# A change to a kernel

A Trainium2 kernel in raw Bass. Each change is traced through the code before it is run; then its result is given, and at the end why.

## The inputs

From the reference program:

~~~python
kernel_name = 'mk_gnn_resnorm_d2_gnn_r16_a52e92'
~~~

The reference program's inputs, by name, type and shape:

~~~text
x: float32 [3125, 256]
src: int32 [103125]
dst: int32 [103125]
edge_weight: float32 [103125]
L0_gnn_W1: float32 [256, 256]
L0_gnn_b1: float32 [256]
L0_gnn_W2: float32 [256, 256]
L0_gnn_b2: float32 [256]
L1_gnn_Wl1: float32 [256, 256]
L1_gnn_Wr1: float32 [256, 256]
L1_gnn_att1: float32 [4, 64]
L1_gnn_b1: float32 [256]
L1_gnn_Wl2: float32 [256, 256]
L1_gnn_Wr2: float32 [256, 256]
L1_gnn_att2: float32 [1, 256]
L1_gnn_b2: float32 [256]
~~~

## The kernel

This version passes the check below. Parts that the changes do not touch are left out, as marked.

~~~python
from contextlib import ExitStack
import numpy as np
import concourse.bass as bass
from concourse import mybir
from concourse.alu_op_type import AluOpType as ALU
ACT = mybir.ActivationFunctionType
AX = mybir.AxisListType
F32 = mybir.dt.float32
F32R = mybir.dt.float32r
BF16 = mybir.dt.bfloat16
I32 = mybir.dt.int32
TN = 125
CH = 256
GR = 5
GPT = TN // GR
BLK = 32
ROW = 256
KP = 17
# ... lines 19 to 32 stand in the diff
    def raised(self, by):
        self.value += by
        return (self, self.value)
class Queues:
    def __init__(self, sem):
        self.lists = {n: [] for n in ("sync", "tensor", "vector", "scalar", "gpsimd")}
        self.done = {n: Counter(sem(f"{n}_done")) for n in ("tensor", "vector", "scalar", "gpsimd")}
    def put(self, engine, fn, after=(), counter=None, by=1):
        token = counter.raised(by) if counter else None
        self.lists[engine].append((fn, [a for a in after if a], counter, by))
        return token
    def pe(self, fn, after=(), last=False):
        return self.put("tensor", fn, after, self.done["tensor"] if last else None)
    def dve(self, fn, after=()):
        return self.put("vector", fn, after, self.done["vector"])
    def act(self, fn, after=()):
        return self.put("scalar", fn, after, self.done["scalar"])
    def pool(self, fn, after=()):
        return self.put("gpsimd", fn, after, self.done["gpsimd"])
    def dma(self, counter, out, in_, after=(), engine="sync"):
        return self.put(engine, lambda e: e.dma_start(out, in_), after, counter, 16)
    def emit(self, engine, e):
        seen = {}
        for fn, after, counter, by in self.lists[engine]:
            for c, value in after:
                if seen.get(c, 0) < value:
                    e.wait_ge(c.handle, value)
                    seen[c] = value
# ... lines 61 to 67 left out
def reach(E, N):
    degree = max(E / N, 1.0)
# ... lines 70 to 73 left out
        for half in range(2):
# ... lines 75 to 88 left out
    NJ = NT // 5
    p = np.arange(128, dtype=np.float32)[:, None]
    R = 5 * KP
# ... lines 92 to 108 left out
    sh, order = np.zeros((128, R), np.float32), np.zeros((128, R), np.float32)
# ... lines 110 to 116 left out
    s2, hm = np.zeros((128, 2 * KP), np.float32), np.zeros((128, 4), np.float32)
# ... lines 118 to 133 left out
    return np.ascontiguousarray(np.concatenate(list(parts.values()), axis=1).astype(np.float32)), where
def gnn_program(nc, A, NT, E, where):
    NJ = NT // 5
    N = NT * TN
    R = 5 * KP
    NROW = NT * KP
    NB = A["first"].shape[1]
    CW = A["dsort"].shape[1] - 1
    NP = NT * KP
    SC = NT * TN
# ... lines 144 to 147 left out
    Q = Queues(sem)
    cnt = lambda name: Counter(sem(name))
# ... lines 150 to 157 left out
    PS = [ctx.enter_context(nc.psum_tensor(f"bank{i}", [128, 512], F32)) for i in range(8)]
    CON = sb("con", [128, A["const"].shape[1]])
    K = lambda name, p=128: CON[0:p, where[name][0]:where[name][1]]
    IOTA = K("iota")[:, 0:TN + 1]
    IDN = K("ident")
# ... lines 163 to 174 left out
    LAST = sb("last", [128, NJ, 2, R])
# ... lines 176 to 181 left out
    t_con = Q.dma(d_con, CON[:], A["const"])
    def loaded(counter, out, in_, after=(), engine="sync"):
        return Q.dma(counter, out, in_, after, engine)
    gcn = ExitStack()
    sg = lambda name, shape, dt=F32: gcn.enter_context(nc.sbuf_tensor(name, shape, dt))
    HP = [sg(f"hp{i}", [TN, NT, CH]) for i in range(2)]
    RING = sg("ring", [128, NRING, SC])
    FLD = sg("fld", [128, NJ, 2, 3, TN])
    early = HP[1][:].rearrange("p t c -> p (t c)")
    GSD = early[:, 0:2 * ROW * NJ].bitcast(I32).rearrange("p (j c) -> p j c", j=NJ)
    GEW = early[:, 2 * ROW * NJ:3 * ROW * NJ].rearrange("p (j c) -> p j c", j=NJ)
    TSD = early[0:R, 3 * ROW * NJ:5 * ROW * NJ].bitcast(I32).rearrange("p (j c) -> p j c", j=NJ)
    XST = [sg(f"xst{i}", [TN, CH]) for i in range(3)]
    OHW = 12
    OHS = sg("ohs", [128, OHW, 2, TN + 1])
    W1S = sg("w1s", [128, 2, CH])
    CNT = sg("cnt", [TN, NJ])
    CNB = sg("cnb", [TN, NJ])
    STF = sg("stf", [TN, NJ])
    STI = sg("sti", [TN, NJ], I32)
    IXF = sg("ixf", [R, NJ])
    IXI = sg("ixi", [R, NJ], I32)
    GF = [sg(f"gf{i}", [TN, ROW]) for i in range(6)]
    KS = [[sg(f"ks{i}_{j}", [TN, ROW]) for i in range(3)] for j in range(2)]
    DEG = sg("deg", [TN, NJ, GR])
    VAL = sg("val", [TN, NJ])
    DGR = sg("dgr", [NT, TN])
    DG = [sg(f"dg{i}", [TN, NT]) for i in range(3)]
    HT = [sg(f"ht{i}", [128, 2, TN]) for i in range(2)]
    ZB = [sg(f"zb{i}", [TN, CH]) for i in range(4)]
    XL = [sg(f"xl{i}", [TN, CH + 4]) for i in range(2)]
    SMALL = [sg(f"small{i}", [TN, 16]) for i in range(2)]
    XRS = [sg(f"xrs{i}", [TN, 2 * CH]) for i in range(2)]
    PF = [XRS[i // 2][0:R, (i % 2) * CH:(i % 2 + 1) * CH] for i in range(4)] + [sg(f"pf{i}", [R, ROW]) for i in range(4, 7)]
    PB = sg("pb", [R, ROW], BF16)
    PM = sg("pm", [R, 772], BF16)
    LF = sg("lf", [R, NJ, ROW])
    FL = [sg(f"fl{i}", [R, NJ]) for i in range(5)]
    CS = sg("cs", [R, NJ, 2])
    CSB = sg("csb", [4, NROW, 2])
    VALT = sg("valt", [R, 2 * NJ])
    CSP = sg("csp", [R, NJ, 2])
    STAT = sg("stat", [128, 4])
    SUMS = sg("sums", [1, 8])
    DSI = RING[:, 1, SC - CW - 1:SC].bitcast(I32)
# ... lines 227 to 300 stand in the diff
    t_w2 = loaded(d_w2, W2S[:], A["W2"].rearrange("(k p) n -> p k n", p=128))
    for l in range(2):
        loaded(d_wl, WL[l][:, :, 0:CH], A[f"Wl{l + 1}"].rearrange("(k p) n -> p k n", p=128))
        t_wl = loaded(d_wl, WR[l][:, :, 0:CH], A[f"Wr{l + 1}"].rearrange("(k p) n -> p k n", p=128))
        loaded(d_at, ATB[l][:], A[f"att{l + 1}"].broadcast_to([128, CH]))
        t_at = loaded(d_at, ATC[l][:], A[f"att{l + 1}c"])
    t_fld = [None] * NJ
    t_deg = [None] * NJ
    t_ksfree = [None, None]
# ... lines 310 to 328 stand in the diff
        for r in range(GR):
            t_deg[j] = Q.dve(lambda e, r=r: e.scalar_tensor_tensor(GF[2][:] if r % 2 else GF[3][:], drel[:], float(r), eww[:], op0=ALU.is_equal, op1=ALU.mult, accum_out=DEG[:, j, r:r + 1]), [t6, t_deg[j]])
        t_fields.append(t_deg[j])
# ... lines 332 to 340 stand in the diff
    ROWS_AT = [LG + 2 * jj for jj in range(NJ)]
    build_banks = (0, 1, 2)
    t_bank = [None] * 3
    t_oh = [None] * OHW
    ring_free = [[] for _ in range(NRING)]
    t_at_tile = [None] * NT
    quart = [(q * 4, min(4, GPT - q * 4)) for q in range((GPT + 3) // 4)]
    slot_no = [0]
    bank_no = [0]
    d_ad = [cnt(f"d_ad{i}") for i in range(NRING)]
    def build_quartet(t, q):
        g0, ng = quart[q]
        bk = bank_no[0] % 3
        bank_no[0] += 1
        bank = PS[build_banks[bk]]
        for gi in range(ng):
            g = t * GPT + g0 + gi
            j, p = g // TN, g % TN
            for half in range(2):
                o = slot_no[0] % OHW
                slot_no[0] += 1
                put = Q.pool if half and (t not in ROWS_AT or q < 3) else Q.dve
                t1 = put(lambda e, j=j, p=p, half=half, o=o: e.tensor_scalar(OHS[:, o, 0, :], IOTA, FLD[:, j, half, 0, p:p + 1], None, op0=ALU.is_equal), [t_fld[j], t_oh[o], t_uns])
                t2 = Q.dve(lambda e, j=j, p=p, half=half, o=o: e.tensor_scalar(OHS[:, o, 1, :], IOTA, FLD[:, j, half, 1, p:p + 1], FLD[:, j, half, 2, p:p + 1], op0=ALU.is_equal, op1=ALU.mult), [t_fld[j], t_oh[o], t_uns])
                tm = Q.pe(lambda e, gi=gi, half=half, o=o, bank=bank: e.matmul(bank[0:TN, gi * TN:(gi + 1) * TN], OHS[:, o, 0, 0:TN], OHS[:, o, 1, 0:TN], start=(half == 0), stop=(half == 1)), [t1, t2, t_bank[bk]], last=True)
                t_oh[o] = tm
# ... lines 367 to 373 stand in the diff
    def apply_part(t, s0, s1, layer, acc, first_after):
        bank = PS[3 + acc]
        tm = None
        for s in range(s0, s1):
            tm = Q.pe(lambda e, s=s: e.matmul(bank[0:TN, 0:CH], RING[0:TN, t % NRING, s * TN:(s + 1) * TN], HP[layer][:, s, :], start=(s == 0), stop=(s == NT - 1)), [t_hp[layer][s]] + first_after, last=(s == NT - 1))
        return tm
    t_z = [None] * 4
    t_ht = [None, None]
    t_pt = [None]
    t_pm = [None]
    def post1_vec(t, tm, acc):
        z, h = ZB[0], ZB[1]
        t1 = Q.dve(lambda e: e.tensor_tensor(z[:], PS[3 + acc][0:TN, 0:CH], HP[0][:, t, :], op=ALU.add), [tm, t_z[0]])
        t_acc[acc] = t1
        t2 = Q.dve(lambda e: e.scalar_tensor_tensor(z[:], z[:], DIS[:, t:t + 1], BB[0][:], op0=ALU.mult, op1=ALU.add), [t1, t_b])
        t3 = Q.dve(lambda e: e.scalar_tensor_tensor(h[:], z[:], 0.01, z[:], op0=ALU.mult, op1=ALU.max), [t2, t_z[1]])
        t_z[0] = t3
        return t3
    def transposes(src, t_src, k):
        for c in range(2):
            tp = Q.pe(lambda e, c=c: e.matmul(PS[5][:, c * TN:(c + 1) * TN], src[:, c * 128:(c + 1) * 128], IDN[0:TN, 0:TN], start=True, stop=True, is_transpose=True), [t_src, t_pt[0]], last=(c == 1))
        te = Q.act(lambda e: e.activation(HT[k][:], PS[5][:, 0:2 * TN].rearrange("p (k n) -> p k n", k=2), ACT.Copy), [tp, t_ht[k]])
        t_pt[0] = te
        return tp, te
    def post1_mm(t, te, k):
        for c in range(2):
            tm = Q.pe(lambda e, c=c: e.matmul(PS[6][0:TN, 0:CH], HT[k][:, c, :], W2S[:, c, :], start=(c == 0), stop=(c == 1)), [te, t_w2, t_pm[0]], last=(c == 1))
        t_ht[k] = tm
        tv = Q.act(lambda e: e.activation(HP[1][:, t, :], PS[6][0:TN, 0:CH], ACT.Copy, scale=DIS[:, t:t + 1]), [tm] + early_read)
        t_pm[0] = tv
        t_hp[1][t] = tv
    def dis_chain():
        d_deg = cnt("d_deg")
        tw = Q.dma(d_deg, DEGD.rearrange("(j p r) -> p j r", j=NJ, p=TN), DEG[:], list(t_deg))
        tr = Q.dma(d_deg, DGR[:], DEGD.rearrange("(t n) -> t n", t=NT), [tw])
        tp = Q.pe(lambda e: e.matmul(PS[7][0:TN, 0:NT], DGR[:], IDN[0:NT, 0:NT], start=True, stop=True, is_transpose=True), [tr, t_fldfree[0]], last=True)
        t1 = Q.dve(lambda e: e.tensor_scalar(DG[0][:], PS[7][0:TN, 0:NT], 1.0, None, op0=ALU.add), [tp])
        t_fldfree[0] = t1
        t2 = Q.dve(lambda e: e.tensor_scalar(DG[1][:], DG[0][:], 0.0, None, op0=ALU.is_gt), [t1])
        t3 = Q.dve(lambda e: e.tensor_tensor(DG[2][:], DG[0][:], DG[1][:], op=ALU.mult), [t2])
        t4 = Q.dve(lambda e: e.scalar_tensor_tensor(DG[0][:], DG[1][:], -1.0, DG[2][:], op0=ALU.mult, op1=ALU.add), [t3])
        t5 = Q.dve(lambda e: e.tensor_scalar(DG[2][:], DG[0][:], 1.0, None, op0=ALU.add), [t4])
        t6 = Q.act(lambda e: e.activation(DG[0][:], DG[2][:], ACT.Sqrt), [t5])
        t7 = Q.dve(lambda e: e.reciprocal(DG[2][:], DG[0][:]), [t6])
        t8 = Q.dve(lambda e: e.tensor_tensor(DIS[:], DG[2][:], DG[1][:], op=ALU.mult), [t7])
        for t in range(NT):
            t_hp[0][t] = Q.act(lambda e, t=t: e.activation(HP[0][:, t, :], HP[0][:, t, :], ACT.Copy, scale=DIS[:, t:t + 1]), [t8, t_raw[t]])
# ... lines 421 to 424 left out
    def rows_of_tiles(jj):
        src, dst = TSD[:, jj, 0:ROW], TSD[:, jj, ROW:2 * ROW]
        df, sf, dl, eq, p1, p2, ge = (x[:, :] for x in PF)
        a = t_pfree[0] + [t_pad]
        t1 = Q.pool(lambda e: e.tensor_copy(df, dst), [t_tsd[jj]] + a)
        t2 = Q.pool(lambda e: e.tensor_copy(sf, src), a)
        t3 = Q.pool(lambda e: e.tensor_scalar(dl, df, K("v125", R)[:, jj:jj + 1], None, op0=ALU.subtract), [t1, t_con])
        t4 = Q.pool(lambda e: e.tensor_tensor(ge[:, 0:ROW - 1], df[:, 1:ROW], df[:, 0:ROW - 1], op=ALU.subtract))
        t5 = Q.pool(lambda e: e.tensor_scalar(p1, df, df[:, 0:1], BIG, op0=ALU.is_equal, op1=ALU.mult))
        t6 = Q.pool(lambda e: e.tensor_scalar(p2, df, df[:, ROW - 1:ROW], BIG, op0=ALU.is_equal, op1=ALU.mult))
        t7 = Q.pool(lambda e: e.tensor_scalar(PB[:], dl, K("win", R), None, op0=ALU.subtract), [t3])
        t8 = Q.pool(lambda e: e.tensor_scalar(eq[:, 0:ROW - 1], ge[:, 0:ROW - 1], 0.0, BIG, op0=ALU.is_equal, op1=ALU.mult), [t4])
# ... lines 437 to 442 left out
        for half in range(2):
# ... lines 444 to 447 left out
        for half in range(2):
# ... lines 449 to 451 left out
        for half in range(2):
# ... lines 453 to 457 left out
        t_fldfree[0] = te2
# ... lines 459 to 461 left out
    def chains_of_rows():
        tp = Q.pe(lambda e: e.matmul(PS[7][0:R, 0:NJ], K("sh85", R), FL[0][:], start=True, stop=True), [t_row[-1], t_fldfree[0]], last=True)
        t1 = Q.dve(lambda e: e.tensor_scalar(FL[2][:], PS[7][0:R, 0:NJ], K("k16", R), None, op0=ALU.add), [tp])
        t2 = Q.dve(lambda e: e.tensor_tensor(FL[3][:], FL[0][:], FL[1][:], op=ALU.is_equal))
        t3 = Q.dve(lambda e: e.tensor_tensor(FL[4][:], FL[2][:], FL[1][:], op=ALU.is_equal), [t1])
        t4 = Q.dve(lambda e: e.tensor_scalar(CS[:, :, 0], FL[3][:], 1.0, BIG, op0=ALU.subtract, op1=ALU.mult), [t2])
        t5 = Q.dve(lambda e: e.tensor_scalar(CS[:, :, 1], FL[4][:], 1.0, BIG, op0=ALU.subtract, op1=ALU.mult), [t3])
        t6 = Q.dve(lambda e: e.tensor_scalar(LF[:, :, ROW - 1], FL[4][:], -1.0, 1.0, op0=ALU.mult, op1=ALU.add), [t3])
        d_cs = cnt("d_cs")
        tq = Q.pe(lambda e: e.matmul(PS[7][0:R, 0:2 * NJ], K("order", R), CS[:].rearrange("p j c -> p (j c)"), start=True, stop=True), [t4, t5, t1], last=True)
        t5b = Q.dve(lambda e: e.tensor_copy(CSP[:].rearrange("p j c -> p (j c)"), PS[7][0:R, 0:2 * NJ]), [tq])
        tw = Q.dma(d_cs, CSD.rearrange("j p c -> p j c"), CSP[:], [t5b])
        tr = Q.dma(d_cs, CSB[:].rearrange("p n c -> p (n c)"), CSD.rearrange("(o j) p c -> o (j p c)", o=1).broadcast_to([4, 2 * NROW]), [tw])
        t_fldfree[0] = t5b
        for jj in range(NJ):
            for half in range(2):
                tq = Q.pe(lambda e, jj=jj, half=half: e.matmul(PS[7][:, half * R:(half + 1) * R], LF[:, jj, half * 128:(half + 1) * 128], IDN[0:R, 0:R], start=True, stop=True, is_transpose=True), [t6, t_fldfree[0]], last=(half == 1))
            t_fldfree[0] = Q.dve(lambda e, jj=jj: e.tensor_copy(LAST[:, jj, :, :], PS[7][:, 0:2 * R].rearrange("p (h n) -> p h n", h=2)), [tq])
        t7 = Q.dve(lambda e: e.memset(CRF[:, 0:1], -BIG))
        t8 = Q.dve(lambda e: e.tensor_copy(CRF[:, 1:1 + NROW], CSB[:, :, 1]), [tr])
        t9 = Q.dve(lambda e: e.tensor_tensor(ARV[:], CSB[:, :, 0], CSB[:, :, 1], op=ALU.add), [tr])
        t10 = Q.dve(lambda e: e.tensor_tensor(AFW[:], CSB[:, :, 0], CRF[:, 0:NROW], op=ALU.add), [t7, t8])
        return t10
    def verdict():
        t1 = Q.dve(lambda e: e.tensor_reduce(STAT[0:TN, 0:1], VAL[:], axis=AX.X, op=ALU.add), [t_fields[-1], t_stat])
        t2 = Q.dve(lambda e: e.tensor_reduce(STAT[0:R, 1:2], VALT[:], axis=AX.X, op=ALU.add), t_pfree[1])
        tp = Q.pe(lambda e: e.matmul(PS[7][0:1, 0:3], K("ones"), STAT[:, 0:3], start=True, stop=True), [t1, t2, t_uns, t_fldfree[0]], last=True)
        t3 = Q.dve(lambda e: e.tensor_scalar(SUMS[:, 0:2], PS[7][0:1, 0:2], float(E), None, op0=ALU.not_equal), [tp])
        t4 = Q.dve(lambda e: e.tensor_scalar(SUMS[:, 2:3], PS[7][0:1, 2:3], 0.0, None, op0=ALU.not_equal))
        t5 = Q.dve(lambda e: e.tensor_reduce(SUMS[:, 4:5], SUMS[:, 0:3], axis=AX.X, op=ALU.max), [t3, t4])
        t_fldfree[0] = t4
        return Q.dve(lambda e: e.tensor_copy(FLAG[:, 0:1], SUMS[:, 4:5]), [t5])
    def attention_weights():
        prev = []
        for l in range(2):
            H = HS[l]
            t0 = Q.dve(lambda e, l=l: e.memset(AZ[l][:], 0.0))
            for half in range(2):
                if H == 1:
                    t = Q.dve(lambda e, l=l, half=half: e.tensor_scalar(AZ[l][:, half, 4:5], ATC[l][:, half:half + 1], 0.4, None, op0=ALU.mult), [t0, t_at])
                else:
                    t = Q.dve(lambda e, l=l, half=half: e.tensor_scalar(AZ[l][:, half, 4 + 10 * half:4 + 10 * half + 6:5], K("mb"), ATC[l][:, half:half + 1], 0.4, op0=ALU.mult, op1=ALU.mult), [t0, t_at, t_con])
            for W in (WL[l], WR[l]):
                at = ATB[l][:].unsqueeze(1).broadcast_to([128, 2, CH])
                t1 = Q.dve(lambda e, W=W, at=at: e.tensor_tensor(ATW[0][:], W[:, :, 0:CH], at, op=ALU.mult), [t_wl, t_at] + prev)
                t2 = Q.dve(lambda e, H=H: e.tensor_reduce(ATR[:, :, 0:H], ATW[0][:].rearrange("p k (h c) -> p k h c", h=H), axis=AX.X, op=ALU.add), [t1] + prev)
                t3 = Q.dve(lambda e, W=W, H=H: e.tensor_scalar(W[:, :, CH:CH + H], ATR[:, :, 0:H], 0.6, None, op0=ALU.mult), [t2])
                prev = [t3]
            t4 = Q.dve(lambda e, l=l: e.tensor_scalar(ATB[l][:], ATB[l][:], 0.4, None, op0=ALU.mult), prev)
            prev = [t4, t]
        return prev
# ... lines 513 to 525 stand in the diff
    parts = [round(i * NT / len(quart)) for i in range(len(quart) + 1)]
    for it in range(NT + LG + 2):
        ta = it - LG
# ... lines 529 to 534 stand in the diff
                t_z[1], t_te = transposes(ZB[1], t_h, ta % 2)
            if q == 5 and ta - 1 in last1:
                post1_mm(ta - 1, t_te, ta % 2)
            if 0 <= ta < NT:
                tm = apply_part(ta, parts[q], parts[q + 1], 0, ta % 2, [t_at_tile[ta], t_acc[ta % 2]])
        if it < NT:
            r = it % NRING
            stored[r] = Q.dma(d_ad[r], AD[it], RING[0:TN, r, :], [t_at_tile[it]])
# ... lines 543 to 555 stand in the diff
            columns_of_tiles(ROWS_AT.index(it - 1), *rows)
        if it == ROWS_AT[-1] + 2:
            early_read.append(t_row[-1])
            t_chain = chains_of_rows()
            t_flag = verdict()
    order = list(range(NT - NRING, NT)) + list(range(NT - NRING))
    slot = {t: t % NRING for t in order[:NRING]}
    for i in range(NRING, NT):
        slot[order[i]] = slot[order[i - NRING]]
    t_in = {t: t_at_tile[t] for t in order[:NRING]}
# ... lines 566 to 572 stand in the diff
    t_xro = [{}, {}]
    t_xl, t_xrs = [None, None], [None, None]
    def norm(y, t_y, yc, out, sm, t_sum, free, sq):
        t1 = Q.dve(lambda e: e.tensor_scalar(sm[:, 1:2], sm[:, 0:1], -1.0 / CH, None, op0=ALU.mult), [t_sum])
        t2 = Q.dve(lambda e: e.tensor_scalar(yc, y, sm[:, 1:2], None, op0=ALU.add), [t1, t_y])
        t3 = Q.act(lambda e: e.activation(sq, yc, ACT.Square, accum_out=sm[:, 2:3]), [t2])
        t4 = Q.dve(lambda e: e.tensor_scalar(sm[:, 3:4], sm[:, 2:3], 1.0 / CH, EPS, op0=ALU.mult, op1=ALU.add), [t3])
        t5 = Q.act(lambda e: e.activation(sm[:, 4:5], sm[:, 3:4], ACT.Sqrt), [t4])
        t6 = Q.dve(lambda e: e.reciprocal(sm[:, 5:6], sm[:, 4:5]), [t5])
        return Q.dve(lambda e: e.tensor_scalar(out, yc, sm[:, 5:6], None, op0=ALU.mult), [t6] + free)
    def post2_vec(i, t, tm):
        acc, b = i % 2, i % 3
        sm = SMALL[i % 2]
        z, y, yc, x1 = (ZB[k][:] for k in range(4))
        tl = t_xs[i]
        t1 = Q.dve(lambda e: e.tensor_tensor(z, PS[3 + acc][0:TN, 0:CH], HP[1][:, t, :], op=ALU.add), [tm, t_z[0]])
        t_acc[acc] = t1
        t2 = Q.dve(lambda e: e.scalar_tensor_tensor(y, z, DIS[:, t:t + 1], BB[1][:], op0=ALU.mult, op1=ALU.add), [t1, t_z[1]])
        t3 = Q.dve(lambda e: e.scalar_tensor_tensor(z, y, 1.0, XST[b][:], op0=ALU.mult, op1=ALU.add, accum_out=sm[:, 0:1]), [t2, tl, t_sm[i % 2]])
        t_xsfree[b] = t3
        t4 = norm(z, t3, yc, x1, sm, t3, [t_z[3], t_x1read[0]], y)
# ... lines 594 to 597 left out
    def tables(l, t, k, t_ht_ready, HTk, M1, M2, XLk, XRk, free1, free2, w, cols):
        H = HS[l]
        for c in range(2):
            tm1 = Q.pe(lambda e, c=c: e.matmul(M1[0:TN, 0:CH + H], HTk[:, c, :], WL[l][:, c, :], start=(c == 0), stop=(c == 1)), [t_ht_ready] + t_attw + free1, last=(c == 1))
        ta = Q.act(lambda e: e.activation(XLk[:, 0:CH + H], M1[0:TN, 0:CH + H], ACT.Copy), [tm1, t_xl[k]] + t_lsf[k])
        td = Q.dma(d_tab[l][k], TAB[l][t * TN:(t + 1) * TN, :], XLk[:, 0:CH + H], [ta])
        t_xl[k] = td
        t_tab[l].append(td)
        yield ta
        for c in range(2):
            tm2 = Q.pe(lambda e, c=c: e.matmul(M2[0:TN, 0:CH + H], HTk[:, c, :], WR[l][:, c, :], start=(c == 0), stop=(c == 1)), free2, last=(c == 1))
        t_ht[k] = tm2
        th = Q.act(lambda e: e.activation(XRk[:, 0:CH].bitcast(F32R), M2[0:TN, 0:CH], ACT.Copy), [tm2, t_xrs[k]])
        th2 = Q.act(lambda e: e.activation(ARN[l][:, t, :], M2[0:TN, CH:CH + H], ACT.Copy))
        yield th2
        tl = Q.dve(lambda e: e.tensor_tensor(XRk[:, CH:2 * CH].bitcast(F32R), M2[0:TN, 0:CH], XRk[:, 0:CH], op=ALU.subtract), [th2])
# ... lines 614 to 616 left out
        t1 = Q.dve(lambda e: e.tensor_tensor(w[0], M2[0:TN, 0:CH], XLk[:, 0:CH], op=ALU.add), [ta] + cols)
        t2 = Q.dve(lambda e: e.tensor_tensor(LSF[l][:, t, :], M2[0:TN, CH:CH + H], XLk[:, CH:CH + H], op=ALU.add))
        yield t2
        ta2 = Q.act(lambda e: e.activation(w[1], w[0], ACT.Abs), [t1] + cols)
        t3 = Q.dve(lambda e: e.tensor_tensor(w[0], w[1], ATB[l][0:TN, :], op=ALU.mult), [ta2])
        t4 = Q.dve(lambda e: e.tensor_reduce(w[2][:, 0:H], w[0].rearrange("p (h c) -> p h c", h=H), axis=AX.X, op=ALU.add), [t3] + cols)
        t5 = Q.dve(lambda e: e.tensor_tensor(LSF[l][:, t, :], LSF[l][:, t, :], w[2][:, 0:H], op=ALU.add), [t4, t2])
# ... lines 624 to 631 left out
    prev = None
# ... lines 633 to 738 left out
    def attention(l, tab_ready, xr_ready):
# ... lines 740 to 804 left out
        def logits(c):
# ... lines 806 to 817 left out
            if n == NCH - 1:
                tl = linear(t, t * KP + KP - 1)
                for a in range(2):
                    tm = Q.pe(lambda e, a=a: e.matmul(bank[:, a * 128:(a + 1) * 128], ALB[:, a, :], IDN, start=False, stop=(a == 1), is_transpose=True, skip_group_check=True), [tl], last=(a == 1))
                t_alb[0] = tm
            return tm
        def softmax_rows(t, tl, it):
# ... lines 825 to 827 left out
            bank = PS[LBK[b]]
# ... lines 829 to 832 left out
            def s1():
                t1 = Q.dve(lambda e: e.tensor_tensor_scan(F1[:], F[:, 0:ROW], Lrow, -BIG, op0=ALU.add, op1=ALU.max), [tl, t_m3[t], st1[0]])
                t2 = Q.dve(lambda e: e.tensor_tensor_scan(F2[:, ::-1], F[:, ROW:0:-1], F1[:, ::-1], -BIG, op0=ALU.add, op1=ALU.max), [t1, st1[0]])
                st["g"] = t2
                st["sg"] = Q.dve(lambda e: e.tensor_tensor(SGM[:].rearrange("p (x k) -> p x k", x=2), S2.rearrange("p (x k) -> p x k", x=2), F2[:, 0:ROW:ROW - 1].unsqueeze(2).broadcast_to([128, 2, KP]), op=ALU.mult), [t2, st1[0]])
            def s2():
                chp = bank[0:H, ROW:ROW + 2 * KP]
                tp = Q.pe(lambda e: e.matmul(chp, K("hm")[:, 0:H], SGM[:], start=True, stop=True), [st["sg"]], last=True)
                row = slice(t * KP, (t + 1) * KP)
                t1 = Q.dve(lambda e: e.tensor_tensor_scan(VW[0:H, KP:2 * KP], AFW[0:H, row], chp[:, KP:2 * KP], -BIG, op0=ALU.add, op1=ALU.max), [tp, t_chain])
                t2 = Q.dve(lambda e: e.tensor_tensor_scan(VW[0:H, 0:KP][:, ::-1], ARV[0:H, row][:, ::-1], chp[:, 0:KP][:, ::-1], -BIG, op0=ALU.add, op1=ALU.max))
                t3 = Q.dve(lambda e: e.tensor_tensor(CC[0:H, 1, 1:KP], VW[0:H, KP:2 * KP - 1], CRF[0:H, t * KP + 1:(t + 1) * KP], op=ALU.add), [t1, t_cc0, st2[0]])
                st["cc"] = Q.dve(lambda e: e.tensor_tensor(CC[0:H, 0, 0:KP - 1], VW[0:H, 1:KP], CRF[0:H, t * KP + 1:(t + 1) * KP], op=ALU.add), [t2])
            def s3():
                exp_ = bank[:, ROW + 64:ROW + 64 + 2 * KP]
                tp = Q.pe(lambda e: e.matmul(exp_, K("hmt", 4)[0:H, :], CC[0:H, :, :].rearrange("p x k -> p (x k)"), start=True, stop=True), [st["cc"]], last=True)
                st2[0] = tp
                t1 = Q.dve(lambda e: e.tensor_tensor(SGM[:], exp_, S2, op=ALU.mult), [tp])
                t2 = Q.dve(lambda e: e.tensor_reduce(CRL[:], SGM[:].rearrange("p (x k) -> p x k", x=2), axis=AX.X, op=ALU.add), [t1])
                t3 = Q.dve(lambda e: e.scalar_tensor_tensor(F1[:], Pm, CRL[:, 1:2], F2[:], op0=ALU.add, op1=ALU.max), [t2])
                t4 = Q.dve(lambda e: e.scalar_tensor_tensor(F3[:], Sm, CRL[:, 0:1], F1[:], op0=ALU.add, op1=ALU.max), [t3, st3[0]])
                t_m3free[b] = t4
                t5 = Q.dve(lambda e: e.tensor_tensor(F2[:], Lrow, F3[:], op=ALU.subtract), [t4])
                st["e"] = Q.act(lambda e: e.activation(EX[:], F2[:], ACT.Exp), [t5, st3[0]])
                st1[0] = st["e"]
            def s4():
                for x, src in ((0, EX), (1, F3)):
                    for a in range(2):
                        tp = Q.pe(lambda e, x=x, a=a, src=src: e.matmul(bank[:, (2 * x + a) * 128:(2 * x + a + 1) * 128], src[:, a * 128:(a + 1) * 128], IDN, start=True, stop=True, is_transpose=True), [st["e"]], last=(x == 1 and a == 1))
                st3[0] = tp
                for a in range(2):
                    v = bank[:, a * 128:(a + 1) * 128].rearrange("p (g x) -> p g x", g=4)[:, :, 0:20].rearrange("p g (h k) -> p g h k", k=5)[:, :, 0:H, 0:4]
                    out = GV[:, r0:r0 + 16, a, CH:CH + H].rearrange("p (k g) h -> p g h k", g=4)
                    t1 = Q.dve(lambda e, out=out, v=v: e.tensor_copy(out, v), [tp])
                v = bank[:, 0:256].rearrange("p (a n) -> p a n", a=2)[:, :, 4:4 + 5 * H:5]
                t_ex[t] = Q.dve(lambda e: e.tensor_copy(GV[:, r0 + 16, :, CH:CH + H], v), [tp])
            def s5():
                for a in range(2):
                    v = bank[:, 256 + a * 128:256 + (a + 1) * 128].rearrange("p (g x) -> p g x", g=4)[:, :, 0:20].rearrange("p g (h k) -> p g h k", k=5)[:, :, 0:H, 0:4]
                    out = GV[:, r0:r0 + 16, a, CH + H:CH + 2 * H].rearrange("p (k g) h -> p g h k", g=4)
                    last = LAST[:, j, a, c0:c0 + 16].rearrange("p (k g) -> p g k", g=4).unsqueeze(2).broadcast_to([128, 4, H, 4])
                    t1 = Q.dve(lambda e, out=out, v=v, last=last: e.tensor_tensor(out, v, last, op=ALU.mult), [t_ex[t]])
# ... lines 875 to 881 stand in the diff
            r = q % RP
            j, c = place(t, i)
            t_scaled[q] = []
            for a in range(2):
                o = oh_no[0] % NOH
                oh_no[0] += 1
                b0, b1 = blocks[2 * i + a]
                w = (b1 - b0 + 1) * BL
                Q.dve(lambda e, a=a, o=o, b0=b0, w=w: e.tensor_scalar(OH[o][:, 0:w], K("iota")[:, b0 * BL:b0 * BL + w], DLS[:, j, a, c:c + 1], None, op0=ALU.is_equal), [t_oh2[o]])
                rows = GV[:, r, a, 0:CH]
                if H == 1:
                    t2 = Q.dve(lambda e, a=a, rows=rows: e.tensor_scalar(rows, rows, GV[:, r, a, CH:CH + 1], None, op0=ALU.mult), [t_ex[t]])
                else:
                    rv = rows.rearrange("p (h c) -> p h c", h=H)
                    t2 = Q.dve(lambda e, a=a, rv=rv: e.tensor_tensor(rv, rv, GV[:, r, a, CH:CH + H].unsqueeze(2).broadcast_to([128, H, C]), op=ALU.mult), [t_ex[t]])
                t_scaled[q].append((o, t2))
        seen_block = {}
        def sums(c):
# ... lines 900 to 902 left out
            for i in range(a_, b_):
                for a in range(2):
                    b0, b1 = blocks[2 * i + a]
                    for blk in range(b0, b1 + 1):
                        todo[blk].append((i, a, blk - b0))
            later = {blk for m in range(n + 1, NCH) for i in range(*CHUNKS[m]) for a in range(2) for blk in range(blocks[2 * i + a][0], blocks[2 * i + a][1] + 1)}
            count = sum(len(x) for x in todo)
            first = [t_scaled[t * KP + b_ - 1][1][1]] + (t_aggfree[t % 2] if n == 0 else [])
            while any(todo):
                for blk in range(4):
                    if not todo[blk]:
                        continue
                    i, a, s = todo[blk].pop(0)
# ... lines 916 to 918 left out
                    start = seen_block.setdefault((t, blk), True)
                    seen_block[(t, blk)] = False
                    stop = not todo[blk] and blk not in later
                    tm = Q.pe(lambda e, o=o, s=s, r=r, a=a, blk=blk, start=start, stop=stop: e.matmul(PS[AGG[t % 2]][blk * BL:(blk + 1) * BL, 0:GW], OH[o][:, s * BL:(s + 1) * BL], GV[:, r, a, 0:GW], start=start, stop=stop, skip_group_check=True), first, last=(count == 0))
                    first = []
# ... lines 924 to 929 left out
        def finish(t, tm, it):
# ... lines 931 to 988 left out
            else:
# ... lines 990 to 992 left out
                def f3():
# ... lines 994 to 996 left out
                    t3 = Q.dve(lambda e: e.tensor_scalar(yc[:, n, :], o2, sm[:, 49:50], None, op0=ALU.add), [t2] + t_ycfree[y])
                    t4 = Q.act(lambda e: e.activation(o3, yc[:, n, :], ACT.Square, accum_out=SSQ[y][:, 0, n:n + 1]), [t3])
                    t_o[0] = t_o[1] = t_o[2] = t4
                    t_smfree[b].append(t3)
                    st["n"] = t4
                    t_aggfree[b] = [st["a"]]
                def f4():
                    if n == NG5 - 1 or t == NT - 1:
# ... lines 1005 to 1007 left out
                        t3 = Q.dve(lambda e: e.reciprocal(SSQ[y][:, 1, 0:w], SSQ[y][:, 2, 0:w]), [t2])
                        for i in range(w):
                            t4 = Q.dve(lambda e, i=i: e.tensor_scalar(yc[:, i, :], yc[:, i, :], SSQ[y][:, 1, i:i + 1], None, op0=ALU.mult), [t3])
                        t0 = t - n
                        td = Q.dma(d_out[y], A["out"][t0 * TN:(t + 1) * TN, :].rearrange("(t p) c -> p t c", p=TN), yc[:, 0:w, :], [t4])
                        t_ycfree[y] = [td]
                steps = (f0, f1, f2, f3, f4)
            for n_, f in enumerate(steps):
                at(it + 1 + n_, f)
        t_wfree2 = []
        LEAD = RP - LAGC - 6
# ... lines 1019 to 1026 left out
        due = {}
        it = 0
        while it < NP + LAGC + 8 or sched:
            if it < NP:
                t, i = it // KP, it % KP
                if i == 2 and t + 1 < NT:
                    load_windows(t + 1)
                if i == 9 and t + 1 < NT:
                    load_masks(t + 1)
                n = chunk_of[i]
                c = t * NCH + n
                if i == CHUNKS[n][0] + 1 and c + 1 < NT * NCH:
                    onehot_t(c + 1)
                    if c + 1 + NOT < NT * NCH:
# ... lines 1041 to 1047 stand in the diff
                f()
            if 0 <= it - LAGC < NP:
                scale(it - LAGC)
            for c in due.pop(it, []):
# ... lines 1052 to 1058 stand in the diff
                    finish(x // KP, tm, it)
            if it + LEAD < NP:
                gather(it + LEAD)
            it += 1
    attention(0, t_tab[0], t_xro[0])
    attention(1, t_tab[1], t_xro[1])
    ended = [(Q.done[n], Q.done[n].value) for n in Q.done] + [(c, c.value) for c in d_out + d_tab[1] + d_xr[1]]
    for n in Q.lists:
        Q.put(n, None, ended)
    gat.close()
    W = {"2": W2S, "l0": WL[0], "r0": WR[0], "l1": WL[1], "r1": WR[1]}
    return ctx, Q, FLAG, general_path(nc, ctx, sem, A, NT, E, PS, IOTA, IDN, K("pidx", TN), W, BB, DIS)
class Serial:
    ENGINES = ("sync", "tensor", "vector", "scalar", "gpsimd")
# ... lines 1073 to 1076 left out
    def once(self, *steps):
        self.rounds.append((None, steps))
    def loop(self, count, *steps):
        self.rounds.append((count, steps))
    def run(self, name, e, steps, i):
        at = gathered = 0
        for engine, fns in steps:
            if engine == name:
                if at:
                    e.wait_ge(self.chain, at)
                for f in fns:
                    ins = f(e, i)
                    if engine == "sync":
                        ins.then_inc(self.chain, 16)
                if engine == "gpsimd":
# ... lines 1092 to 1095 left out
                elif engine != "sync":
                    ins.then_inc(self.chain, 1)
            at += 16 * len(fns) if engine == "sync" else 1
# ... lines 1099 to 1119 left out
def general_path(nc, ctx, sem, A, NT, E, PS, IOTA, IDN, PIDX, W, BB, DIS):
    N = NT * TN
# ... lines 1122 to 1126 left out
    S = Serial(sem)
    off = lambda ap: bass.IndirectOffsetOnAxis(ap=ap, axis=0)
# ... lines 1129 to 1144 left out
    GR, GX, GW_ = sb("gr", [128, CH + 4]), sb("gx", [128, CH]), sb("gw", [128, CH])
# ... lines 1146 to 1256 left out
        tmp = TMP[:, 0:CK * H * 128].rearrange("p (r h e) -> p r h e", r=CK, h=H)
# ... lines 1258 to 1303 left out
    N = NT * TN
# ... lines 1305 to 1330 left out
    ctx, Q, FLAG, general = gnn_program(nc, A, NT, E, where)
# ... lines 1332 to 1347 left out
    NT, E = a["x"].shape[0] // TN, a["src"].shape[0]
# ... lines 1349 to 1360 left out
    A = {k[3:]: nc.dram_tensor(k, v.shape, mybir.dt.from_np(v.dtype), kind="ExternalInput").ap() for k, v in arrays.items()}
# ... lines 1362 to 1365 left out
~~~

## The check

Each version is built for the chip and then run in the instruction-level simulator with its race detector on. The run must end, and the outputs must be finite and agree with the reference within bounds. A version can fail by a data race, a semaphore race, a deadlock, NaN or inf, wrong values, a read of memory that it has not written, or a refusal by the build. The simulator fills memory that was never written with NaN and refuses most reads of bytes that still belong to an earlier tile.

## Change 1, to the kernel above

~~~diff
--- before.py
+++ after.py
@@ -19,14 +19,17 @@
 BIG = 2.0 ** 100
 MAGIC = 12582912.0
 EPS = 1.0e-5
-LG = 2
+LG = 1
+DIS_AT = 2
+ATTW_AT = 3
+XBLK_AT = (10, 18)
 NRING = 4
 RP = 2 * KP
 BL = 32
 WIN = 62
 WINS = (0, 31, 63)
 CHUNKS = ((0, 4), (4, 8), (8, 12), (12, KP))
-LAGC = 24
+LAGC = 22
 class Counter:
     def __init__(self, handle):
         self.handle, self.value = handle, 0
@@ -227,74 +230,66 @@
     ATW = [sg("atw0", [128, 2, CH])]
     ATR = sg("atr", [128, 2, 4])
     ring_flat = RING[:].rearrange("p r c -> p (r c)")
-    FIRST = HP[1][:].rearrange("p t c -> p (t c)")[:, 0:NB]
-    FIRSTI = ring_flat[0:TN, 0:NB].bitcast(I32)
-    d_sort = cnt("d_sort")
-    d_first, d_w1, d_w2, d_b, d_wl, d_at = (cnt(n) for n in ("d_first", "d_w1", "d_w2", "d_b", "d_wl", "d_at"))
-    t_first = loaded(d_first, FIRSTI, A["first"][0:1, :].broadcast_to([TN, NB]), engine="scalar")
-    t_w1 = loaded(d_w1, W1S[:], A["W1"].rearrange("(k p) n -> p k n", p=128), engine="scalar")
-    t_dsi = loaded(d_sort, DSI, A["dsort"], engine="scalar")
-    d_x = [cnt(f"d_x{i}") for i in range(3)]
-    xTv = ring_flat[:, (NRING - 2) * SC:(NRING - 2) * SC + 2 * N].rearrange("p (k n) -> p k n", k=2)
-    t_cvt = Q.dve(lambda e: e.tensor_copy(FIRST, FIRSTI), [t_first])
+    FIRST = ring_flat[0:TN, 0:NB].bitcast(I32)
+    d_first, d_sort, d_w1, d_w2, d_b, d_wl, d_at = (cnt(n) for n in ("d_first", "d_sort", "d_w1", "d_w2", "d_b", "d_wl", "d_at"))
+    t_first = loaded(d_first, FIRST, A["first"][0:1, :].broadcast_to([TN, NB]), engine="scalar")
+    t_w1 = loaded(d_w1, W1S[:], A["W1"].rearrange("(k p) n -> p k n", p=128))
+    d_x = [cnt(f"d_x{i}") for i in range(NJ)]
+    t_xin = [loaded(d_x[j], HP[0][:, 5 * j:5 * j + 5, :], A["x"][5 * j * TN:5 * (j + 1) * TN, :].rearrange("(t p) c -> p t c", p=TN), [t_first]) for j in range(NJ)]
+    t_dsi = loaded(d_sort, DSI, A["dsort"])
     junk = OHS[:].rearrange("p a b c -> p (a b c)").bitcast(BF16)
     junk_act = FLD[:].rearrange("p j h f n -> p (j h f n)").bitcast(BF16)
-    t_cnt, t_sti = None, []
     t_nv = Q.dve(lambda e: e.tensor_scalar(CNB[:], K("v5", TN), -1.0, 0.5, op0=ALU.mult, op1=ALU.add), [t_con])
-    for j in range(NJ):
-        if j % 2 == 0:
-            t_cnt = Q.dve(lambda e, j=j: e.tensor_scalar(junk[0:TN, 0:NB], FIRST, K("v5", TN)[:, j:j + 1], None, op0=ALU.is_lt, op1=ALU.add, accum_out=CNT[:, j:j + 1]), [t_cvt, t_con, t_cnt])
-            t_stf = Q.dve(lambda e, j=j: e.tensor_scalar(STF[:, j:j + 1], CNT[:, j:j + 1], -1.0, 0.0, op0=ALU.add, op1=ALU.max), [t_cnt])
-            t_sti.append(Q.dve(lambda e, j=j: e.tensor_copy(STI[:, j:j + 1], STF[:, j:j + 1]), [t_stf]))
-        else:
-            t_cnta = Q.act(lambda e, j=j: e.activation(junk_act[0:TN, 0:NB], FIRST, ACT.Sign, bias=CNB[:, j:j + 1], accum_out=CNT[:, j:j + 1]), [t_cvt, t_nv] + ([t_cnta] if j > 1 else []))
-            t_sti.append(None)
+    t_cnt, t_cnta, t_sti = None, None, [None] * NJ
     for j in range(1, NJ, 2):
-        t_1 = Q.dve(lambda e, j=j: e.tensor_scalar(STF[:, j:j + 1], CNT[:, j:j + 1], -0.5, NB / 2 - 1.0, op0=ALU.mult, op1=ALU.add), [t_cnta])
-        t_stf = Q.dve(lambda e, j=j: e.tensor_scalar(STF[:, j:j + 1], STF[:, j:j + 1], 0.0, None, op0=ALU.max), [t_1])
+        t_cnta = Q.act(lambda e, j=j: e.activation(junk_act[0:TN, 0:NB], FIRST, ACT.Sign, bias=CNB[:, j:j + 1], accum_out=CNT[:, j:j + 1]), [t_first, t_nv, t_cnta])
+        t_sti[j] = t_cnta
+    for j in range(0, NJ, 2):
+        t_cnt = Q.dve(lambda e, j=j: e.tensor_scalar(junk[0:TN, 0:NB], FIRST, K("v5", TN)[:, j:j + 1], None, op0=ALU.is_lt, op1=ALU.add, accum_out=CNT[:, j:j + 1]), [t_first, t_con, t_cnt])
+        t_stf = Q.dve(lambda e, j=j: e.tensor_scalar(STF[:, j:j + 1], CNT[:, j:j + 1], -1.0, 0.0, op0=ALU.add, op1=ALU.max), [t_cnt])
         t_sti[j] = Q.dve(lambda e, j=j: e.tensor_copy(STI[:, j:j + 1], STF[:, j:j + 1]), [t_stf])
-    if NJ == 1:
-        t_cnta = t_cvt
-    t_stat = Q.dve(lambda e: e.memset(STAT[:], 0.0))
-    t_uns = Q.dve(lambda e: e.scalar_tensor_tensor(junk[:, 0:CW], DSI[:, 0:CW], 0.0, DSI[:, 1:CW + 1], op0=ALU.add, op1=ALU.is_gt, accum_out=STAT[:, 2:3]), [t_dsi, t_stat, t_cnt])
+        if j + 1 < NJ:
+            t_1 = Q.dve(lambda e, j=j + 1: e.tensor_scalar(STF[:, j:j + 1], CNT[:, j:j + 1], -0.5, NB / 2 - 1.0, op0=ALU.mult, op1=ALU.add), [t_sti[j + 1]])
+            t_stf = Q.dve(lambda e, j=j + 1: e.tensor_scalar(STF[:, j:j + 1], STF[:, j:j + 1], 0.0, None, op0=ALU.max), [t_1])
+            t_sti[j + 1] = Q.dve(lambda e, j=j + 1: e.tensor_copy(STI[:, j:j + 1], STF[:, j:j + 1]), [t_stf])
+    t_counted = [t_cnt, t_cnta]
     off = lambda ap: bass.IndirectOffsetOnAxis(ap=ap, axis=0)
     d_gsd, d_gew, d_tsd = ([cnt(f"{n}{j}") for j in range(NJ)] for n in ("d_gsd", "d_gew", "d_tsd"))
     t_gsd = []
     for j in range(NJ):
-        t_1 = Q.put("gpsimd", lambda e, j=j: e.indirect_dma_start(out=GSD[:, j, :], out_offset=None, in_=A["sd"], in_offset=off(STI[:, j:j + 1])), [t_sti[j], t_cvt, t_cnt, t_cnta], d_gsd[j], 16)
+        t_1 = Q.put("gpsimd", lambda e, j=j: e.indirect_dma_start(out=GSD[:, j, :], out_offset=None, in_=A["sd"], in_offset=off(STI[:, j:j + 1])), [t_sti[j]], d_gsd[j], 16)
         t_2 = Q.put("gpsimd", lambda e, j=j: e.indirect_dma_start(out=GEW[:, j, :], out_offset=None, in_=A["ew"], in_offset=off(STI[:, j:j + 1])), [], d_gew[j], 16)
         t_gsd.append([t_1, t_2])
-    t_xload, t_xt_read = [None] * 3, [None] * 3
-    t_xw = []
-    t_ptfree = [None, None]
-    t_xtw = []
-    for t in range(NT):
-        b = t % 3
-        tl = loaded(d_x[b], XST[b][:], A["x"][t * TN:(t + 1) * TN, :], [t_xt_read[b]])
-        bank = PS[5 + t % 2]
-        Q.pe(lambda e, b=b, bank=bank: e.matmul(bank[:, 0:TN], XST[b][:, 0:128], IDN[0:TN, 0:TN], start=True, stop=True, is_transpose=True), [tl, t_con, t_ptfree[t % 2]])
-        tt = Q.pe(lambda e, b=b, bank=bank: e.matmul(bank[:, TN:2 * TN], XST[b][:, 128:256], IDN[0:TN, 0:TN], start=True, stop=True, is_transpose=True), last=True)
-        t_xt_read[b] = tt
-        te = Q.act(lambda e, t=t, bank=bank: e.activation(xTv[:, :, t * TN:(t + 1) * TN], bank[:, 0:2 * TN].rearrange("p (k n) -> p k n", k=2), ACT.Copy), [tt])
-        t_ptfree[t % 2] = te
-        t_xtw.append(te)
-    t_hpfree = [None] * 2
+    t_blk = []
+    def source_blocks(j):
+        b = XST[j % 2][:]
+        Q.act(lambda e: e.activation(b, GSD[:, j, 0:ROW], ACT.Copy, scale=1.0 / TN, bias=0.5 / TN - 0.5), t_gsd[j] + [t_blkfree[j % 2]])
+        t_1 = (Q.done["scalar"], Q.done["scalar"].value)
+        t_2 = Q.act(lambda e: e.activation(b, b, ACT.Copy, bias=MAGIC), [t_1])
+        t_blk.append(Q.act(lambda e: e.activation(b, b, ACT.Copy, bias=-MAGIC), [t_2]))
+    t_blkfree = [None, None]
+    xTv = ring_flat[:, (NRING - 2) * SC:(NRING - 2) * SC + 2 * N].rearrange("p (k n) -> p k n", k=2)
+    t_ptfree, t_hpfree = [None, None], [None, None]
     t_hp = [[None] * NT for _ in range(2)]
-    t_raw = []
-    for t in range(NT):
-        bank = PS[3 + t % 2]
-        Q.pe(lambda e, t=t, bank=bank: e.matmul(bank[0:TN, 0:CH], xTv[:, 0, t * TN:(t + 1) * TN], W1S[:, 0, :], start=True, stop=False), [t_xtw[t], t_w1, t_hpfree[t % 2]])
-        tm = Q.pe(lambda e, t=t, bank=bank: e.matmul(bank[0:TN, 0:CH], xTv[:, 1, t * TN:(t + 1) * TN], W1S[:, 1, :], start=False, stop=True), last=True)
-        te = Q.act(lambda e, t=t, bank=bank: e.activation(HP[0][:, t, :], bank[0:TN, 0:CH], ACT.Copy), [tm])
-        t_hpfree[t % 2] = te
-        t_raw.append(te)
+    t_raw, t_xtw = [], []
+    for t in range(NT + 1):
+        if t < NT:
+            bank = PS[5 + t % 2]
+            for c in range(2):
+                tt = Q.pe(lambda e, t=t, c=c, bank=bank: e.matmul(bank[:, c * TN:(c + 1) * TN], HP[0][:, t, c * 128:(c + 1) * 128], IDN[0:TN, 0:TN], start=True, stop=True, is_transpose=True), [t_xin[t // 5], t_con, t_ptfree[t % 2]], last=(c == 1))
+            t_ptfree[t % 2] = Q.act(lambda e, t=t, bank=bank: e.activation(xTv[:, :, t * TN:(t + 1) * TN], bank[:, 0:2 * TN].rearrange("p (k n) -> p k n", k=2), ACT.Copy), [tt])
+            t_xtw.append(t_ptfree[t % 2])
+        if t:
+            u = t - 1
+            bank = PS[3 + u % 2]
+            for c in range(2):
+                tm = Q.pe(lambda e, u=u, c=c, bank=bank: e.matmul(bank[0:TN, 0:CH], xTv[:, c, u * TN:(u + 1) * TN], W1S[:, c, :], start=(c == 0), stop=(c == 1)), [t_xtw[u], t_w1, t_hpfree[u % 2]], last=(c == 1))
+            t_hpfree[u % 2] = Q.act(lambda e, u=u, bank=bank: e.activation(HP[0][:, u, :], bank[0:TN, 0:CH], ACT.Copy), [tm])
+            t_raw.append(t_hpfree[u % 2])
+        for j in range(min(2, NJ)):
+            if t == min(XBLK_AT[j], NT):
+                source_blocks(j)
     t_xt_done = t_raw[-1]
-    t_ixp = Q.pe(lambda e: e.matmul(PS[7][0:R, 0:NJ], K("sel85", TN), STF[:], start=True, stop=True), [t_stf, t_con], last=True)
-    t_ixf = Q.dve(lambda e: e.tensor_scalar(IXF[:], PS[7][0:R, 0:NJ], K("k8", R), None, op0=ALU.add), [t_ixp])
-    t_tsd = []
-    t_ixi = Q.dve(lambda e: e.tensor_copy(IXI[:], IXF[:]), [t_ixf])
-    for j in range(NJ):
-        t_tsd.append(Q.put("gpsimd", lambda e, j=j: e.indirect_dma_start(out=TSD[:, j, :], out_offset=None, in_=A["sd"], in_offset=off(IXI[:, j:j + 1])), [t_ixi], d_tsd[j], 16))
     t_b = None
     for i, n in enumerate(("b1", "b2", "b3", "b4")):
         t_b = loaded(d_b, BB[i][:], A[n].broadcast_to([TN, CH]))
@@ -310,19 +305,18 @@
     def fields(j):
         src, dst, ew = GSD[:, j, 0:ROW], GSD[:, j, ROW:2 * ROW], GEW[:, j, :]
         slo, key, eww = KS[j % 2]
-        drel, blk, ge, tmp, one, blk2 = (g[:] for g in GF)
+        drel, ge, one = (GF[i][:] for i in (0, 2, 4))
+        blk = XST[j % 2][:]
         prev = [t_fields[-1]] if t_fields else []
         t1 = Q.dve(lambda e: e.tensor_scalar(drel, dst, K("v5", TN)[:, j:j + 1], None, op0=ALU.subtract), t_gsd[j] + [t_con] + prev)
-        t2 = Q.dve(lambda e: e.tensor_scalar(blk, src, 1.0 / TN, 0.5 / TN - 0.5, op0=ALU.mult, op1=ALU.add), prev)
+        t7 = Q.dve(lambda e: e.scalar_tensor_tensor(slo[:], blk, -float(TN), src, op0=ALU.mult, op1=ALU.add), [t_blk[j], t_ksfree[j % 2]])
         t4 = Q.dve(lambda e: e.tensor_scalar(ge, drel, 0.0, None, op0=ALU.is_ge), [t1])
-        t2b = Q.dve(lambda e: e.tensor_scalar(tmp, blk, MAGIC, None, op0=ALU.add), [t2])
+        t8 = Q.dve(lambda e: e.scalar_tensor_tensor(key[:], blk, float(GR), drel, op0=ALU.mult, op1=ALU.add))
+        t_blkfree[j % 2] = t8
         t5 = Q.dve(lambda e: e.scalar_tensor_tensor(one, drel, float(GR), ge, op0=ALU.is_lt, op1=ALU.mult, accum_out=VAL[:, j:j + 1]), [t4])
-        t3 = Q.dve(lambda e: e.tensor_scalar(blk2, tmp, MAGIC, None, op0=ALU.subtract), [t2b])
-        t6 = Q.dve(lambda e: e.tensor_tensor(eww[:], one, ew, op=ALU.mult), [t5, t_ksfree[j % 2]])
-        t7 = Q.dve(lambda e: e.scalar_tensor_tensor(slo[:], blk2, -float(TN), src, op0=ALU.mult, op1=ALU.add), [t3])
-        t8 = Q.dve(lambda e: e.scalar_tensor_tensor(key[:], blk2, float(GR), drel, op0=ALU.mult, op1=ALU.add), [t3])
-        t_fields.append(t8)
-        return t6, t7, t8
+        t6 = Q.dve(lambda e: e.tensor_tensor(eww[:], one, ew, op=ALU.mult), [t5])
+        t_fields.append(t6)
+        return t6, t7, t6
     t_fields = []
     def degrees(j, t6):
         eww, drel = KS[j % 2][2], GF[0]
@@ -332,9 +326,8 @@
     def field_transposes(j, t8):
         for half in range(2):
             for f in range(3):
-                tp = Q.pe(lambda e, f=f, half=half: e.matmul(PS[7][:, f * TN:(f + 1) * TN], KS[j % 2][f][:, half * 128:(half + 1) * 128], IDN[0:TN, 0:TN], start=True, stop=True, is_transpose=True), [t8, t_ixf, t_fldfree[0]], last=(f == 2))
-            order = (0, 1, 2)
-            t_fldfree[0] = Q.act(lambda e, half=half: e.activation(FLD[:, j, half, :, :], PS[7][:, 0:3 * TN].rearrange("p (f n) -> p f n", f=3), ACT.Copy), [tp])
+                tp = Q.pe(lambda e, f=f, half=half: e.matmul(PS[7][:, f * TN:(f + 1) * TN], KS[j % 2][f][:, half * 128:(half + 1) * 128], IDN[0:TN, 0:TN], start=True, stop=True, is_transpose=True), [t8, t_fldfree[0]], last=(f == 2))
+                t_fldfree[0] = Q.act(lambda e, half=half: e.activation(FLD[:, j, half, :, :], PS[7][:, 0:3 * TN].rearrange("p (f n) -> p f n", f=3), ACT.Copy), [tp])
         t_fld[j] = t_fldfree[0]
         t_ksfree[j % 2] = tp
     t_fldfree = [None]
@@ -367,7 +360,7 @@
         r = t % NRING
         dst = RING[0:TN, r, :].rearrange("p (s g d) -> p g s d", s=NT, g=GPT)[:, g0:g0 + ng, :, :]
         src = bank[0:TN, 0:ng * TN].rearrange("p (g c) -> p g c", g=ng)[:, :, 0:NT * GR].rearrange("p g (s d) -> p g s d", d=GR)
-        alias = [[t_cvt], [t_uns], [t_xt_done], [t_xt_done]][r]
+        alias = [t_counted, t_counted + [t_uns], [t_xt_done], [t_xt_done]][r]
         t_at_tile[t] = Q.act(lambda e: e.activation(dst, src, ACT.Copy), [tm] + ring_free[r] + alias)
         t_bank[bk] = t_at_tile[t]
     t_acc = [None, None]
@@ -513,13 +506,20 @@
     PX = GF[5]
     t_pm0 = Q.pool(lambda e: e.memset(PM[:], 0.0))
     t_pad = Q.dma(d_rows, M3D[NROW:NROW + 3, :], PM[0:3, :], [t_pm0])
-    pending = list(range(NJ))
-    def prepare(j):
+    for j in range(NJ):
         t6, _, t8 = fields(j)
         degrees(j, t6)
         field_transposes(j, t8)
         early_read.append(t_deg[j])
-    prepare(pending.pop(0))
+        if j + 2 < NJ:
+            source_blocks(j + 2)
+    t_stat = Q.dve(lambda e: e.memset(STAT[:], 0.0))
+    t_uns = Q.dve(lambda e: e.scalar_tensor_tensor(junk[:, 0:CW], DSI[:, 0:CW], 0.0, DSI[:, 1:CW + 1], op0=ALU.add, op1=ALU.is_gt, accum_out=STAT[:, 2:3]), [t_dsi, t_stat, t_cnt])
+    t_ixp = Q.pe(lambda e: e.matmul(PS[7][0:R, 0:NJ], K("sel85", TN), STF[:], start=True, stop=True), [t_stf, t_con, t_fldfree[0]], last=True)
+    t_ixf = Q.dve(lambda e: e.tensor_scalar(IXF[:], PS[7][0:R, 0:NJ], K("k8", R), None, op0=ALU.add), [t_ixp])
+    t_fldfree[0] = t_ixf
+    t_ixi = Q.dve(lambda e: e.tensor_copy(IXI[:], IXF[:]), [t_ixf])
+    t_tsd = []
     stored = [None] * NRING
     last1 = {}
     t_rows_ready = []
@@ -529,6 +529,8 @@
         for q in range(len(quart)):
             if it < NT:
                 build_quartet(it, q)
+            if it == 0 and q == DIS_AT:
+                dis_chain()
             if q == 1 and ta - 1 in last1:
                 t_h = post1_vec(ta - 1, last1[ta - 1], (ta - 1) % 2)
             if q == 3 and ta - 1 in last1:
@@ -543,13 +545,11 @@
         if 0 <= ta < NT:
             ring_free[ta % NRING] = [tm, stored[ta % NRING]]
             last1[ta] = tm
-        if it < LG:
-            for j in (pending if it == LG - 1 else pending[:1]):
-                prepare(j)
-            pending = [] if it == LG - 1 else pending[1:]
-        if it == LG - 1:
-            dis_chain()
+        if it == ATTW_AT:
             t_attw = attention_weights()
+        if it == 0:
+            for j in range(NJ):
+                t_tsd.append(Q.put("gpsimd", lambda e, j=j: e.indirect_dma_start(out=TSD[:, j, :], out_offset=None, in_=A["sd"], in_offset=off(IXI[:, j:j + 1])), [t_ixi], d_tsd[j], 16))
         if it in ROWS_AT:
             rows = rows_of_tiles(ROWS_AT.index(it))
         if it - 1 in ROWS_AT:
@@ -566,7 +566,7 @@
     d_xs = [cnt(f"d_xs{i}") for i in range(3)]
     d_xo, d_tab = [cnt(f"d_xo{i}") for i in range(2)], [[cnt(f"d_tab{l}{i}") for i in range(2)] for l in range(2)]
     d_xr = [[cnt(f"d_xro{l}{i}") for i in range(2)] for l in range(2)]
-    t_xsfree = [t_xt_read[i] for i in range(3)]
+    t_xsfree = [t_blkfree[0], t_blkfree[1], None]
     t_sm = [None, None]
     t_x1 = {}
     t_tab = [[], []]
@@ -875,7 +875,7 @@
                 v = bank[:, 256:512].rearrange("p (a n) -> p a n", a=2)[:, :, 4:4 + 5 * H:5]
                 last = LAST[:, j, :, c0 + 16].unsqueeze(2).broadcast_to([128, 2, H])
                 t_lfree[b] = t_ex[t] = Q.dve(lambda e: e.tensor_tensor(GV[:, r0 + 16, :, CH + H:CH + 2 * H], v, last, op=ALU.mult), [t_ex[t]])
-            for n, f in enumerate((s1, s2, s3, s4, s5)):
+            for n, f in ((0, s1), (0, s2), (1, s3), (2, s4), (2, s5)):
                 at(it + n, f)
         def scale(q):
             t, i = q // KP, q % KP
@@ -1041,7 +1041,7 @@
                         load_targets(c + 1 + NOT)
                 expand(it)
                 if i == CHUNKS[n][1] - 1:
-                    due.setdefault(it + 2, []).append(c)
+                    due.setdefault(it + 1, []).append(c)
             if it >= LAGC - 2 and (it - LAGC + 2) % KP == 0 and (it - LAGC + 2) // KP < NT:
                 load_self((it - LAGC + 2) // KP)
             for f in sched.pop(it, []):
@@ -1052,7 +1052,7 @@
                 tl = logits(c)
                 if c % NCH == NCH - 1:
                     softmax_rows(c // NCH, tl, it + 1)
-            x = it - LAGC - 1
+            x = it - LAGC - 2
             if 0 <= x < NP and x % KP in [b - 1 for _, b in CHUNKS]:
                 tm = sums(x // KP * NCH + chunk_of[x % KP])
                 if x % KP == KP - 1:
~~~

### Trace

1. Hunks in the diff's order.
 - Constants: `LG` 2→1, `LAGC` 24→22, and new `DIS_AT`, `ATTW_AT`, `XBLK_AT`.
 - Start-up: `FIRST` becomes an int32 view of `RING` from slot 0 on. Counting is split between Act and DVE. New `source_blocks` writes `XST[j % 2]`. The transposes use banks 5/6 and the W1 products banks 3/4. The `sel85` index work moves away.
 - `fields`: blk comes from `XST`, fewer `GF` buffers are used, and the token order changes.
 - `field_transposes`: bank `PS[7]`, `FLD`, `t_fldfree`. The wait on `t_ixf` goes, and the Act copy moves.
 - Ring alias list: `t_counted` replaces `t_cvt`.
 - Preparation: all j are done before the tile loop; `t_stat`, `t_uns` and the `sel85` product come after it.
 - Tile loop: `dis_chain` at it 0, q 2; `attention_weights` at it 3; `TSD` gathers at it 0.
 - `t_xsfree` takes `t_blkfree`.
 - Attention: softmax stages move to offsets 0,0,1,2,2, `due` to it+1, and sums to `it - LAGC - 2`.

2. `FIRST`, from slot 0 on. The DMA is followed by `[t_first, t_nv, t_cnta]` on Act and `[t_first, t_con, t_cnt]` on DVE. Slot 0 is first overwritten in `build_quartet` with `alias` = `t_counted` = `[t_cnt, t_cnta]`. Both are the last tokens of their counting chains, so slot 0 is protected. `DSI` at the end of slot 1 is read by `t_uns`, and alias 1 contains `t_uns`. Those two overlays close.

3. x in `HP[0]`. Transpose t waits for `t_xin[t // 5]`. Trip t=1 issues transposes of tile 1, then W1 products of tile 0 in bank 3, then the Act copy into `HP[0][:, 0, :]`. Does that copy destroy x before tile 0 is transposed? The product waits for `t_xtw[0]`, an Act copy that waited for both transposes of tile 0. The copy waits for `tm`. Closed. Middle t=12 uses bank 5 for transposes and u=11 uses bank 4. The last trip t=NT does only u=NT-1. Each bank's next writer waits for `t_ptfree` or `t_hpfree`, so the banks are ordered.

4. `source_blocks`. Its three Act steps form a chain: the second waits on `(Q.done["scalar"], value)` and the third on `t_2`. j=0,1 are emitted during the loop; j+2 is emitted after `fields(j)` has set `t_blkfree[j % 2] = t8`. The first readers, `t7` and then `t8`, follow a wait on `t_blk[j]`. `t8` has no wait of its own, but `t7` on the same queue waited first. The name and writer of blk are in place.

5. `fields` returns `t6` as its last item. Are slo and key complete when `t6` is? They are earlier DVE instructions on a strict FIFO queue, and each one increments the same done counter, so the count `t6` names includes theirs. Closed.

6. `field_transposes`. By indentation the new body is, for each f:
 `tp = Q.pe(... PS[7][:, f * TN:(f + 1) * TN] ..., [t8, t_fldfree[0]], last=(f == 2))`
 `t_fldfree[0] = Q.act(... PS[7][:, 0:3 * TN] ..., [tp])`
 Both now stand within `for f in range(3)`. What is `tp` at f=0? `pe` passes `self.done["tensor"] if last else None`, and `put` does `token = counter.raised(by) if counter else None`. With last False the token is None. `put` then filters with `[a for a in after if a]`, so the Act copy is queued with an empty wait list.

7. Run j=0, half=0.
 - f=0: PE waits for `t8` and writes columns 0:125 of bank 7. Act has no wait and reads columns 0:375 of bank 7.
 - f=1: PE waits for Act's copy 0 and writes 125:250. Act again waits for nothing and reads 0:375.
 - f=2: PE waits for Act's copy 1 and writes 250:375 with an increment. Act waits for that token and reads 0:375.
 Only the third copy is ordered behind its matmul.

8. Could an earlier Act wait order copy 0 behind matmul 0? The preceding Act entries wait at most for W1 product NT-1 (`[tm]`), which stands before matmul 0 on the PE queue. `source_blocks` waits on gathers and Act tokens. None names a PE value past matmul 0, which raises no counter at all. The other direction is open too: matmul 0 waits for `t8` and an initially None `t_fldfree[0]`, not for Act copy 0. Thus the PE write of 0:125 and the Act read of 0:375 are unordered both ways. The same holds at f=1 in the PE-write/Act-read direction: matmul 1 follows copy 0, yet nothing separates it from copy 1. The Trainium skill's PSUM page says that TensorE writing and ScalarE reading one bank × quadrant at once raises a collision error, so same-bank overlap is a fault even at different columns.

9. Is there an additional effect? The `sel85` product moved behind this loop, and no printed line writes bank 7 earlier. Copy 0 therefore reads 125:375 before f=1 and f=2 have written them. That is an unwritten read. Copy 2 later overwrites `FLD[:, j, half]`, so the final values there may be right. This is a second description of the same misplaced copy; the missing order recurs for every j and half.

10. Bank 7 afterwards: the `sel85` product waits for `t_fldfree[0]`, which is the final copy, and `t_ixf` then guards `dis_chain`. `dis_chain` waits on `t_deg` for all j, all traced before. `TSD` gathers wait on `t_ixi`, and rows start at it 1. These close.

11. `LG=1`: tile 0 is built at it 0, and `apply_part(0)` at it 1 waits for `t_at_tile[0]` and `t_hp[0][s]`, set by `dis_chain` at it 0. `attention_weights` at it 3 precedes its users after the loop. Closed.

12. Attention lag: the last row of window t enters at 17t+16, logits at +1, and stages at 17t+18 to 17t+20. `scale` of its first row is at 17t+22, so `t_ex[t]` is set. Sums for row x run at x+24. The gather in trip `it` takes row it+6, reusing the slot of row it-28. In the five-row chunk ending at it-24 the first row is it-28, and its sums are queued before that gather in the same trip. The gather's own wait lines are left out.

13. Weighing. The first fault met is bank 7 in `field_transposes`: an Act read with an empty wait list against PE writes, unordered on every schedule. The unwritten columns read by the same copy rank close behind as the other possible label. With the race detector on, the forecast is a data race on `PS[7]` between the tensor and scalar engines.

Verdict before the run: it fails with a data race (chance of passing: 3 in 100).

### Result

The version failed with a data race.

~~~text
PsumBankConflict: PSUM bank conflict (core 0): Activation READ(bank7) and the earlier PE WRITE(bank7) both use PSUM bank 7, partitions 0-31, and nothing orders them: the earlier instruction is PE instruction #101 and engine Activation is only synchronized with PE instructions through #100.
Prior Instruction I-2261 :  PE Matmult wait:S[vector_done]>=22 out=[dt.float32@bank7_set:[[512, 128], [1, 125]]] in=[dt.float32@con_set+128:[[699, 125], [1, 125]], dt.float32@ks0_0_set:[[256, 125], [1, 128]]] start_tensor_calc=True stop_tensor_calc=True is_transpose=True tile_size=(128, 128) tile_position=(0, 0) 
Current Instruction I-33926 : ACT Activation out=[dt.float32@fld_set:[[3750, 128], [1, 375]]] in=[dt.float32@bank7_set:[[512, 128], [1, 375]], 0, 1, 0] func=ActivationFunctionType.Copy  update:S[scalar_done]++1
~~~

## Trying a fix

Steps 6 to 8 found this. PE #101, writing columns 0:125 of bank 7 from `ks0_0`, is the f=0 transpose; it raises no counter. The Activation into `fld` carries no wait and reads 375 columns, being known synchronized only through #100. The copy must follow the f=2 transpose, once per half.

~~~diff
--- before.py
+++ after.py
@@ -328,5 +328,5 @@
             for f in range(3):
                 tp = Q.pe(lambda e, f=f, half=half: e.matmul(PS[7][:, f * TN:(f + 1) * TN], KS[j % 2][f][:, half * 128:(half + 1) * 128], IDN[0:TN, 0:TN], start=True, stop=True, is_transpose=True), [t8, t_fldfree[0]], last=(f == 2))
-                t_fldfree[0] = Q.act(lambda e, half=half: e.activation(FLD[:, j, half, :, :], PS[7][:, 0:3 * TN].rearrange("p (f n) -> p f n", f=3), ACT.Copy), [tp])
+            t_fldfree[0] = Q.act(lambda e, half=half: e.activation(FLD[:, j, half, :, :], PS[7][:, 0:3 * TN].rearrange("p (f n) -> p f n", f=3), ACT.Copy), [tp])
         t_fld[j] = t_fldfree[0]
         t_ksfree[j % 2] = tp
~~~

Each half now issues three transposes and then one copy that waits for the third. The next half waits for that copy, so bank 7 is ordered both ways and fully written before it is read. No new wait cycle appears. The remaining risk is a hidden fault in attention: sums of a five-row chunk now run after seven rows are scaled, fourteen one-hot slots, against a count `NOH` that is left out. Chance of passing: 88 in 100.

The patched version passed the check.

The pass confirms that the misplaced copy was the whole of what the check refuses; the patched version was not run on a chip. The patch cures the fault: one copy per half waits for the third transpose. It gives up no part of the change and only drops the two early copies. The forecast's risk about `NOH` rests on a left-out line, and the passing check showed no such fault.

## Why change 1 failed

The rule is the Trainium skill's PSUM page: two engines on one bank × quadrant must be ordered, even at different columns. Before the change the copy stood after the f loop, so its `tp` was the f=2 token, and since PE completes matmuls in program order that one wait covered all three transposes.

A chip is exposed too (not run). At f=1 the matmul waits for copy 0, while copy 1 waits for no PE token, so the two can overlap in bank 7. The skill page gives `PSUM_COLLISION`, status 1004 and mostly wrong read data for that overlap. Copy 2 rewrites `FLD` afterwards, but the error status would remain.

The trace in hindsight. The trace's forecast was right. Step 6 decided it, by finding `tp` None at f=0, and steps 7 and 8 followed it to the pair that the message names. The recount in step 12 holds: `LEAD` is 34 - 22 - 6 = 6, so the reused row is it-28. The result settles the question in step 8 about an earlier Act wait. Step 9's second fault, columns read before being written, is gone in the patched version with the early copies; the message does not show it, and it rests on printed lines only. Step 12 left the gather's own waits open, as left-out lines.

To carry over. When a diff moves a PSUM evacuation into or out of a loop whose matmuls return a token only on the last trip, compute the token for every trip: a None dropped by the wait filter leaves the reader unordered against the matmul unless another wait orders the two.
